# A change to a kernel

A Trainium2 kernel in raw Bass. Each change is traced through the code before it is run; then its result is given, and at the end why.

## The inputs

From the reference program:

~~~python
kernel_name = 'mk_prb_d2_jaxref_r4_2d12f4'
~~~

The reference program's inputs, by name, type and shape:

~~~text
L0_attn_x: float32 [1, 2048, 512]
L0_attn_Wqkv: float32 [512, 1536]
L0_attn_bqkv: float32 [1536]
L0_attn_Wo: float32 [512, 512]
L0_attn_bo: float32 [512]
L0_ffn_Wg: float32 [2, 512]
L0_ffn_W0a: float32 [1024, 512]
L0_ffn_b0a: float32 [1024]
L0_ffn_W0b: float32 [512, 1024]
L0_ffn_b0b: float32 [512]
L0_ffn_W1a: float32 [1024, 512]
L0_ffn_b1a: float32 [1024]
L0_ffn_W1b: float32 [512, 1024]
L0_ffn_b1b: float32 [512]
L1_attn_log_decay: float32 [16]
L1_attn_Wq: float32 [512, 512]
L1_attn_Wk: float32 [512, 512]
L1_attn_Wv: float32 [512, 512]
L1_attn_Wo: float32 [512, 512]
L1_attn_Wg1: float32 [512, 32]
L1_attn_Wg2: float32 [32, 512]
L1_attn_norm_w: float32 [512]
L1_ffn_w1: float32 [1408, 512]
L1_ffn_w2: float32 [1408, 512]
L1_ffn_w3: float32 [512, 1408]
~~~

## The kernel

This version passes the check below. Parts that the changes do not touch are left out, as marked.

~~~python
from contextlib import ExitStack
import numpy as np
import concourse.bass as bass
from concourse import mybir
F32 = mybir.dt.float32
F32R = mybir.dt.float32r
BF16 = mybir.dt.bfloat16
U32, I32 = mybir.dt.uint32, mybir.dt.int32
ALU = mybir.AluOpType
ACT = mybir.ActivationFunctionType
AX = mybir.AxisListType
P = 128
T = 2048
D = 512
KT = D // P
CH = 512
NCH = T // CH
NH = 16
HD = D // NH
HPG = P // HD
TT = CH // P
QT = T // P
NT = QT + 1
FH = 1024
# ... lines 25 to 28 left out
NEG = -1e30
class Stage:
# ... lines 31 to 38 left out
    def sb(self, name, shape, dt=F32):
        return self.stack.enter_context(self.nc.sbuf_tensor(f"{self.name}_{name}", shape, dt))
    def ps(self, name, shape):
        return self.stack.enter_context(self.nc.psum_tensor(f"{self.name}_{name}", shape, F32))
# ... lines 43 to 53 left out
class Chain:
    def __init__(self, eng, sem, base):
        self.eng, self.sem, self.base, self.n = eng, sem, base, 0
    def link(self, ins):
        self.n += 1
        ins.then_inc(self.sem, 1)
        self.eng.wait_ge(self.sem, self.base + self.n)
def wait_alone(pool, sem, value, passed):
    pool.wait_ge(sem, value)
# ... lines 63 to 75 left out
class WeightSplit:
    def __init__(self, st, width, pieces, depth=4, stage=None):
        if stage is None:
            stage = [st.sb(f"wstage{i}", [P, width])[:] for i in range(depth)]
        self.pieces, self.stage, self.depth = pieces, stage, len(stage)
        self.loaded = [st.sem(f"w_loaded{i}") for i in range(self.depth)]
        self.hi_done = st.sem("w_hi_done")
        self.lo_done = st.sem("w_lo_done")
    def load(self, eng, j):
        src, hi, lo = self.pieces[j]
        if j >= self.depth:
            eng.wait_ge(self.lo_done, j - self.depth + 1)
        eng.dma_start(self.stage[j % self.depth][:, 0:src.shape[-1]], src).then_inc(self.loaded[j % self.depth], 16)
    def load_all(self, eng):
        for j in range(len(self.pieces)):
            self.load(eng, j)
    def hi(self, act, j):
        src, hi, lo = self.pieces[j]
        act.wait_ge(self.loaded[j % self.depth], 16 * (j // self.depth + 1))
        act.activation(hi, self.stage[j % self.depth][:, 0:src.shape[-1]], ACT.Copy).then_inc(self.hi_done, 1)
    def hi_by(self, pool, j):
        src, hi, lo = self.pieces[j]
        pool.wait_ge(self.loaded[j % self.depth], 16 * (j // self.depth + 1))
        pool.tensor_copy(hi, self.stage[j % self.depth][:, 0:src.shape[-1]]).then_inc(self.hi_done, 1)
    def hi_all(self, act):
        for j in range(len(self.pieces)):
            self.hi(act, j)
    def lo(self, eng, j):
        src, hi, lo = self.pieces[j]
        eng.wait_ge(self.hi_done, j + 1)
        eng.tensor_tensor(lo, self.stage[j % self.depth][:, 0:src.shape[-1]], hi.bitcast(F32),
                          ALU.subtract).then_inc(self.lo_done, 1)
    def lo_all(self, eng):
        for j in range(len(self.pieces)):
            self.lo(eng, j)
    def wait(self, pe, n=None):
        pe.wait_ge(self.lo_done, len(self.pieces) if n is None else n)
class Quantizer:
    WIDTH = GH // 2
    PIECES = D * GH // P // WIDTH
    def __init__(self, st, weights):
# ... lines 117 to 123 left out
        self.cut, self.made, self.stored = st.sem("q_cut"), st.sem("q_made"), st.sem("q_stored")
    def run(self, pool):
        pieces = [0, 0]
        adds = [0]
        def step(ins):
            ins.then_inc(self.summed, 1)
            adds[0] += 1
            pool.wait_ge(self.summed, adds[0])
        def magnitude(out, x):
            step(pool.tensor_scalar(self.above[:], x, 0.0, 2.0, ALU.max, ALU.mult))
            step(pool.tensor_tensor(out, self.above[:], x, ALU.subtract))
        def add(acc, x):
            step(pool.tensor_tensor(acc, acc, x, ALU.add))
        def fold(buf, n):
            while n > 1:
                add(buf[:, 0:n // 2], buf[:, n - n // 2:n])
# ... lines 140 to 142 left out
        def load(src, k):
            pool.dma_start(self.raw[k % 2][:], pieces_of(src)[k]).then_inc(self.loaded[k % 2], 16)
            pieces[k % 2] += 1
        for j, (w_d, q_d, sums_d) in enumerate(self.weights):
            load(w_d, 0)
            load(w_d, 1)
            for k in range(self.PIECES):
                pool.wait_ge(self.loaded[k % 2], pieces[k % 2] * 16)
                if k == 0:
                    magnitude(self.below[:], self.raw[0][:])
                else:
                    magnitude(self.raw[k % 2][:], self.raw[k % 2][:])
                    add(self.below[:], self.raw[k % 2][:])
                if k + 2 < self.PIECES:
                    load(w_d, k + 2)
            load(w_d, 0)
            load(w_d, 1)
# ... lines 160 to 166 left out
            for i, half in enumerate((0.5, -0.5)):
                pool.tensor_scalar(self.thr[:, i:i + 1], self.total[:, 0:1], 1.0 / (D * GH), 1e-8, ALU.mult, ALU.add
                                   ).then_inc(self.thr_set, 1)
                pool.wait_ge(self.thr_set, 4 * j + 2 * i + 1)
                pool.tensor_scalar(self.thr[:, i:i + 1], self.thr[:, i:i + 1], half, None, ALU.mult
                                   ).then_inc(self.thr_set, 1)
                pool.wait_ge(self.thr_set, 4 * j + 2 * i + 2)
            for k in range(self.PIECES):
                n = j * self.PIECES + k
                pool.wait_ge(self.loaded[k % 2], pieces[k % 2] * 16)
                if n:
                    pool.wait_ge(self.made, n)
# ... lines 179 to 185 left out
                pool.tensor_tensor(self.out[:], self.above[:], self.below[:], ALU.subtract).then_inc(self.made, 1)
                pool.wait_ge(self.made, n + 1)
                pool.dma_start(pieces_of(q_d)[k], self.out[:].bitcast(F32)).then_inc(self.stored, 16)
                if k + 2 < self.PIECES:
                    load(w_d, k + 2)
        pool.wait_ge(self.stored, len(self.weights) * self.PIECES * 16)
def three_passes(pe, out, wh, wl, xh, xl, first, last):
    pe.matmul(out, wh, xh, start=first, stop=False)
    pe.matmul(out, wh, xl, start=False, stop=False)
    return pe.matmul(out, wl, xh, start=False, stop=last)
def rsqrt_newton(dve, chain, out, tmp, root, var, eps):
    chain.link(dve.reciprocal(out, root))
    newton_step(dve, chain, out, tmp, var, eps)
def newton_step(dve, chain, out, tmp, var, eps):
    chain.link(dve.tensor_tensor(tmp, out, out, ALU.mult))
    chain.link(dve.scalar_tensor_tensor(out=tmp, in0=var, scalar=eps, in1=tmp, op0=ALU.add, op1=ALU.mult))
    chain.link(dve.tensor_scalar(tmp, tmp, -0.5, 1.5, ALU.mult, ALU.add))
    chain.link(dve.tensor_tensor(out, out, tmp, ALU.mult))
class TokenNorm:
    LINKS = 5
    def __init__(self, st, x, xh, xl, ident, turned_out, eps, raw=None):
        self.raw = x if raw is None else raw
        self.x, self.xh, self.xl, self.ident, self.out, self.eps = x, xh, xl, ident, turned_out, eps
# ... lines 209 to 213 left out
        self.normed, self.turned = st.sem("ln_normed"), st.sem("ln_turned")
        self.xh_ready, self.xl_ready = st.sem("ln_xh_ready"), st.sem("ln_xl_ready")
    def stats(self, dve, c, arrived):
        for t in range(TT):
            arrived(t)
            if t == 0 and c:
                dve.wait_ge(self.counted, c * TT)
            dve.bn_stats(self.halves[:, t, :], self.raw[c % 2][:, t, :]).then_inc(self.halved, 1)
        for t in range(TT):
            dve.wait_ge(self.halved, c * TT + t + 1)
            dve.bn_aggr(self.mv[c % 2][:, t, :], self.halves[:, t, :]).then_inc(self.counted, 1)
    def take_root(self, act, c):
        act.wait_ge(self.counted, (c + 1) * TT)
        if c:
            act.wait_ge(self.newton, c * self.LINKS)
        act.activation(self.root[:], self.mv[c % 2][:, :, 1], ACT.Sqrt, bias=self.eps[:, 0:1]).then_inc(self.root_ready, 1)
    def normalize(self, dve, c):
        dve.wait_ge(self.root_ready, c + 1)
        if c:
            dve.wait_ge(self.normed, c * TT)
        chain = Chain(dve, self.newton, c * self.LINKS)
        rsqrt_newton(dve, chain, self.inv[:], self.tmp[:], self.root[:], self.mv[c % 2][:, :, 1], LN_EPS)
        assert chain.n == self.LINKS
        for t in range(TT):
            dve.tensor_scalar(self.x[c % 2][:, t, :], self.raw[c % 2][:, t, :], self.mv[c % 2][:, t, 0:1], self.inv[:, t:t + 1],
                              ALU.subtract, ALU.mult).then_inc(self.normed, 1)
    def turn(self, pe, c):
        if c:
            pe.wait_ge(self.xl_ready, c * KT)
        for t in range(TT):
# ... lines 244 to 258 stand in the diff
        self.cst = st.sb("cst", [P, 3, P])
        self.ident, self.neg_q = (st.sb(n, [P, P], BF16) for n in ("ident", "neg_q"))
        self.v_stored = st.sem("v_stored")
    @staticmethod
    def operands(t):
        return t[0:KROWS, 1, :].rearrange("p (h t) -> p h t", h=2)
def load_queries(eng, q, p, t, qh_d, ql_d, aq_d, arrived):
    rows = slice(p * 2 * HD, (p + 1) * 2 * HD)
    for b, q_d in enumerate((qh_d, ql_d, qh_d)):
        eng.dma_start(q[b * HD:(b + 1) * HD, :, t].bitcast(F32),
                      q_d[rows, t].rearrange("(h f) t -> f h t", h=2)).then_inc(arrived, 16)
    eng.dma_start(q[QROWS:SROWS, :, t].bitcast(F32),
                  aq_d[p * 8:p * 8 + 8, t].rearrange("(h r) t -> r h t", h=2)).then_inc(arrived, 16)
def load_keys(eng, k, p, t, kh_d, kl_d, ak_d, arrived):
    rows = slice(p * 2 * HD, (p + 1) * 2 * HD)
    for b, k_d in enumerate((kh_d, kh_d, kl_d)):
        eng.dma_start(k[b * HD:(b + 1) * HD, :, t].bitcast(F32),
                      k_d[rows, t].rearrange("(h f) t -> f h t", h=2)).then_inc(arrived, 16)
    eng.dma_start(k[QROWS:KROWS, :, t].bitcast(F32),
                  ak_d[p * 12:p * 12 + 12, t].rearrange("(h r) t -> r h t", h=2)).then_inc(arrived, 16)
LOADS = 4
# ... lines 280 to 294 stand in the diff
        wg, product = st.sb("wg", [P, 2, D]), st.sb("product", [P, D])
        wg_in, wg_ready, gated = st.sem("wg_in"), st.sem("wg_ready"), st.sem("gated")
        full = st.sb("full", [P, 4, CH])
        hi, lo = st.sb("hi", [P, 4, CH], F32R), st.sb("lo", [P, 4, CH], F32R)
        rounded = st.sb("rounded", [P, T], F32R)
        al_in, al_rounded, al_stored = st.sem("al_in"), st.sem("al_rounded"), st.sem("al_stored")
        acc = st.ps("acc", [P, 4, CH])
        turned = st.ps("turned", [P, KT, CH])
        b_in, ident_in, eps_set = st.sem("b_in"), st.sem("ident_in"), st.sem("eps_set")
        first_in = [st.sem(f"first_in{t}") for t in range(TT)]
        x_in = [st.sem(f"x_in{i}") for i in range(2)]
        made, taken = st.sem("made"), st.sem("taken")
        hi_ready, lo_ready = st.sem("hi_ready"), st.sem("lo_ready")
        xn_stored = [st.sem(f"xn_stored{i}") for i in range(2)]
        qk_stored = [st.sem(f"qk_stored{i}") for i in range(4)]
        v_stored = early.v_stored
        norm = TokenNorm(st, x, xh, xl, ident, turned, eps)
        bf_ready, pair_in = st.sem("bf_ready"), st.sem("pair_in")
        block = st.block()
        @block.sync
        def _(sp):
            def load_x(c):
                if c >= 2:
                    sp.wait_ge(norm.turned, (c - 1) * KT)
                    sp.wait_ge(gated, (c - 1) * TT)
                    sp.wait_ge(xn_stored[c % 2], 16)
                sp.dma_start(x[c % 2][:], rows_of(x_d, c)).then_inc(x_in[c % 2], 16)
# ... lines 322 to 327 stand in the diff
            load_x(1)
            for c in range(NCH):
                sp.wait_ge(norm.normed, (c + 1) * TT)
                sp.dma_start(rows_of(xn_d, c), x[c % 2][:]).then_inc(xn_stored[c % 2], 16)
                if c + 2 < NCH:
                    load_x(c + 2)
                for m in range(NQK):
                    sp.wait_ge(lo_ready, c * NQK + m + 1)
                    f = slice(m % KT * P, (m % KT + 1) * P)
                    for dst, src in ((qh_d, hi), (ql_d, lo)) if m < KT else ((kh_d, hi), (kl_d, lo)):
                        sp.dma_start(dst[f, c * CH:(c + 1) * CH], src[:, m % 4, :].bitcast(F32)
                                     ).then_inc(qk_stored[m % 4], 16)
                if c == 0:
                    sp.wait_ge(al_stored, len(alibi) * 16)
                sp.wait_ge(qk_stored[0], (c + 1) * 64)
                t = slice(c * CH, (c + 1) * CH)
                load_queries(sp, Early.operands(early.wah), 0, t, qh_d, ql_d, alibi[0][1], pair_in)
                load_keys(sp, Early.operands(early.wbh), 0, t, kh_d, kl_d, alibi[1][1], pair_in)
                sp.wait_ge(taken, (c + 1) * NP)
                sp.dma_start(rows_of(v_d, c), vb[:]).then_inc(v_stored, 16)
            for sem, n in [(xn_stored[i], NCH // 2) for i in range(2)] + [
                    (qk_stored[i], NCH * 2 * NQK // 4) for i in range(4)] + [
                    (pair_in, NCH * 2 * LOADS)]:
                sp.wait_ge(sem, n * 16)
        @block.tensor
        def _(pe):
# ... lines 354 to 378 stand in the diff
            def xn_high(c):
                if c >= 2:
# ... lines 381 to 407 stand in the diff
            def first_tile(t):
                dve.wait_ge(first_in[t], 16)
            def chunk_in(c):
                return lambda t: dve.wait_ge(x_in[c % 2], ((c + 1) // 2) * 16) if t == 0 else None
            def low(n):
# ... lines 413 to 465 stand in the diff
        def _(pool):
            ws.lo_all(pool)
            for j, (src, dst) in enumerate(alibi):
                rows = rounded[0:src.shape[0], :]
                pool.dma_start(rows.bitcast(F32), src).then_inc(al_in, 16)
                pool.wait_ge(al_in, 16 * j + 16)
                pool.tensor_copy(rows, rows.bitcast(F32)).then_inc(al_rounded, 1)
                pool.wait_ge(al_rounded, j + 1)
                pool.dma_start(dst, rows.bitcast(F32)).then_inc(al_stored, 16)
                pool.wait_ge(al_stored, 16 * j + 16)
QROWS, SROWS, KROWS = 3 * HD, 3 * HD + 4, 3 * HD + 6
MAIN = [(c, kt) for c in range(NCH) for kt in range(TT * (c + 1))]
UNITS = [(t, g) for t in range(QT) for g in range(t // TT + 1)]
NS = len(MAIN)
NPAIR = NH // 2
CHUNK_END = [sum(TT * (b + 1) for b in range(c + 1)) for c in range(NCH)]
RANKS_AT, PLACES_AT = NPAIR * NS - QT, NPAIR * NS - TT - 1
LEAD, FIRST_LEAD = 28, 12
MAX_LAG, MOVE_LAG = 1, 1
RING_BANKS, COPY_AT, SECOND_VALUES_AT = 7, 2, 16
def main_span(c, kt):
# ... lines 487 to 505 left out
class ScoreRing:
    def __init__(self):
# ... lines 508 to 516 left out
        for i, product in enumerate(self.order):
            pair = sorted((2 * i % RING_BANKS, (2 * i + 1) % RING_BANKS))
            self.banks[product] = pair
            self.freed[product] = [user.get(b) for b in pair]
            user.update({b: (*product, h) for h, b in enumerate(pair)})
        self.age = {product: i for i, product in enumerate(self.order)}
    def heads(self, product):
        return sorted(range(2), key=lambda h: self.age[self.freed[product][h][:2]] if self.freed[product][h] else -1)
    def score_done(self, g, h):
        return 2 * g + self.heads(("score", g)).index(h) + 1
    def parts(self, ring, product):
        low, high = self.banks[product]
        if high == low + 1:
            return [(slice(0, 2), ring[:, low:high + 1, :])]
        return [(slice(h, h + 1), ring[:, b:b + 1, :]) for h, b in enumerate((low, high))]
class Route:
    def __init__(self, st):
        self.diff = st.sb("diff", [P, QT])
        self.idx, self.take = st.sb("idx", [P, NT], U32), st.sb("take", [P, NT], U32)
        self.f0, self.f1, self.expert = st.sb("f0", [P, NT]), st.sb("f1", [P, NT]), st.sb("expert", [P, NT], I32)
class Router:
    PAD, PARTS, COLS = 16, 5, 3 * NT
    def __init__(self, st, rt, room, lanes, cst_d, out):
        self.rt, self.cst_d, self.out = rt, cst_d, out
        taken = [0]
        def take(n):
            taken[0] += n
            return room[:, taken[0] - n:taken[0]]
        self.cst = take(2 * P + NT + 1 + 2 * QT + P + NT)
        cuts = np.cumsum([0, P, P, NT + 1, QT, QT, P, NT])
        self.tri, self.ones, self.starts, self.token, self.tile, self.lane, self.dump = (
            self.cst[:, int(i):int(j)] for i, j in zip(cuts[:-1], cuts[1:]))
# ... lines 549 to 562 left out
    def load(self, eng):
        eng.dma_start(self.cst, self.cst_d).then_inc(self.cst_in, 16)
    def count(self, dve):
# ... lines 566 to 569 left out
        chain.link(dve.tensor_scalar(self.counts[:, 0, pad:], self.rt.diff[:], 0.0, None, ALU.is_ge))
        for i in range(self.PARTS - 1):
            shift = 2 ** i
            chain.link(dve.tensor_tensor(self.counts[:, i + 1, pad:], self.counts[:, i, pad:],
                                         self.counts[:, i, pad - shift:pad + QT - shift], ALU.add))
# ... lines 575 to 586 left out
    def places(self, dve):
# ... lines 588 to 598 left out
        chain.link(dve.tensor_scalar(rt.f1[:], rt.f0[:], -1.0, 1.0, ALU.mult, ALU.add))
        chain.link(dve.tensor_copy(rt.expert[:], rt.f1[:]))
        chain.link(dve.tensor_reduce(self.base, rt.f0[:], AX.X, ALU.add))
        chain.link(dve.tensor_scalar(self.base, self.base, float(P), None, ALU.mult))
        chain.link(dve.tensor_tensor(self.place, self.token, rank, ALU.subtract))
        chain.link(dve.tensor_scalar(self.place, self.place, self.base, None, ALU.add))
# ... lines 605 to 614 left out
        whole = self.passed[:, :, 0:NT]
        dve.tensor_tensor(tiles, whole, by_tile(self.tile, NT), ALU.mult).then_inc(self.placed, 1)
        dve.tensor_scalar(lanes, whole, self.token[:, 0:1], None, ALU.mult).then_inc(self.placed, 1)
        dve.tensor_copy(ones, whole).then_inc(self.placed, 1)
# ... lines 619 to 635 left out
def attention_stage(nc, early, aq_d, ak_d, qh_d, ql_d, kh_d, kl_d, v_d, att_d, sum_d, rt, route_d, w, ahead, ternary):
    with Stage(nc, "att") as st:
        ident, neg_q, neg_q32, neg_k = early.ident, early.neg_q, early.cst[:, 1, :], early.cst[:, 2, :]
# ... lines 639 to 643 left out
        turned = st.sb("turned", [P, P])
        split = turned[:].rearrange("p (t a h) -> p a h t", t=TT, h=2)[:, 0:2]
        rows = [st.sb(f"rows{i}", [P, TT, HD]) for i in range(2)]
        att = st.sb("att", [P, 2, CH])
        warm = st.sb("warm", [P, 1])
# ... lines 649 to 661 left out
        NG, NN = NPAIR * NS, NPAIR * NCH
        ws = WeightSplit(st, FH, ahead, 2)
# ... lines 664 to 669 left out
        def move_rows(eng, n, heads=(0, 1)):
            p, c = divmod(n, NCH)
            eng.wait_ge(rows_ready, n + 1)
            for h in heads:
                to = qs[p % 2][SROWS:SROWS + 2, h, c * CH:(c + 1) * CH].bitcast(F32).rearrange("a (t b q) -> a t b q", t=TT, q=HD)
                for b in range(P // HD):
                    eng.dma_start(to[:, :, b, :], rows[n % 2][b * HD + h:b * HD + h + 3:2, :, :]).then_inc(row_in[n % 2], 16)
        def moved_at(n):
            made = step_of_unit(min(last_unit_of(n) + (MAX_LAG if last_unit_of(n) >= FIRST_LEAD else 0), NG - 1))
# ... lines 679 to 690 left out
        first, late, whole = slice(0, T - CH), slice(T - CH, T), slice(0, T)
        keys_ahead, keys_behind = slice(0, T // 2), slice(T // 2, T)
        @block.sync
        def _(sp):
            def store(p, c):
                n = p * NCH + c
                sp.wait_ge(copied, n + 1)
                for h in range(2):
                    o, s = (HD, 0) if h == 0 else (2 * HD, 3 * HD)
                    sp.dma_start(att_d[(p * 2 + h) * HD:(p * 2 + h + 1) * HD, c * CH:(c + 1) * CH],
                                 att[o:o + HD, c % 2, :]).then_inc(stored[c % 2], 16)
                    sp.dma_start(sum_d[p * 2 + h:p * 2 + h + 1, c * CH:(c + 1) * CH], att[s:s + 1, c % 2, :]
                                 ).then_inc(stored[c % 2], 16)
            sp.wait_ge(early.v_stored, NCH * 16)
# ... lines 705 to 730 left out
        def _(pe):
            def wait_freed(product, h):
# ... lines 733 to 810 left out
        def _(act):
            def copy_out(p, c):
# ... lines 813 to 816 left out
                act.activation(att[:, c % 2, :], outp[:], ACT.Copy).then_inc(copied, 1)
# ... lines 818 to 837 left out
        def _(dve):
            def over_heads(table, hs):
                return table.rearrange("p (a c) -> p a c", a=1).to_broadcast([P, hs.stop - hs.start, P])
            def take(v):
# ... lines 842 to 844 left out
                if masked_by_vector(v):
                    for hs, banks in rg.parts(ring, ("unit", v)):
                        block = banks[:, :, width - P:width]
                        last = dve.tensor_tensor(block, block, over_heads(neg_q32, hs), ALU.add)
# ... lines 849 to 853 left out
            def mask(g):
                off, _ = main_span(*MAIN[g % NS])
                for i, h in enumerate(rg.heads(("score", g))):
                    block = ring[:, rg.banks["score", g][h], off:off + P]
                    dve.wait_ge(scored, 2 * g + i + 1)
                    dve.tensor_tensor(block, block, neg_k, ALU.add).then_inc(masked, 1)
            def finish_max(n, link):
                c = n % NCH
                if link == 0:
# ... lines 863 to 865 left out
                    ins = dve.tensor_reduce(negmax[:], maxes[:, :, c * TT:(c + 1) * TT, 0:c + 1], AX.X, ALU.max, negate=True)
                else:
                    dve.wait_ge(max_step, n * MAX_LINKS + link)
                if link == 1:
                    ins = dve.tensor_copy(split[:, 0].bitcast(F32R), negmax[:])
                if link == 2:
                    ins = dve.tensor_tensor(split[:, 1].bitcast(F32R), negmax[:], split[:, 0], ALU.subtract)
                if link == 3:
                    if n >= 2:
                        dve.wait_ge(row_in[n % 2], n // 2 * ROW_MOVES)
                    dve.transpose(rows[n % 2][:].rearrange("p t q -> p (t q)"), turned[:]).then_inc(rows_ready, 1)
                else:
                    ins.then_inc(max_step, 1)
            dve.wait_ge(turned_set, 1)
            last_units = {last_unit_of(n): n for n in range(NN)}
            for kind, n in rg.order:
# ... lines 882 to 891 left out
                if (kind, n) == ("score", RANKS_AT - 1):
                    dve.wait_ge(summed, (NPAIR - 1) * NS)
                    dve.wait_ge(ws.lo_done, len(ahead))
# ... lines 895 to 902 left out
        def _(pool):
            pool.memset(turned[:], 0.0).then_inc(turned_set, 1)
            for i in range(2):
                pool.memset(vs[i][:].rearrange("p t (a b) -> p t a b", b=HD)[:, :, 0:4:3, :], 1.0).then_inc(ones_set, 1)
# ... lines 907 to 912 left out
            pool.wait_ge(early.v_stored, NCH * 16)
# ... lines 914 to 919 left out
def attention_constants():
    i, j = np.arange(P)[:, None], np.arange(P)[None, :]
    cst = np.stack([np.eye(P), np.where(j > i, NEG, 0.0), np.where(i > j, NEG, 0.0)], axis=1).astype(np.float32)
    slope = np.float32([1.0 / 2 ** (h / 2) for h in range(NH)])
    hi = (slope.view(np.uint32) & np.uint32(0xFFFFF000)).view(np.float32)
# ... lines 925 to 934 left out
class ExpertWeights:
    def __init__(self, st, early, carried, up_d, down_d, wo_d):
# ... lines 937 to 940 left out
        def pieces(e):
# ... lines 942 to 949 left out
def projection_stage(nc, w, rt, xg, spread_d, xn_d, x_d, att_d, sum_d, out_d):
# ... lines 951 to 954 left out
    with Stage(nc, "proj") as st:
# ... lines 956 to 959 left out
        acc = st.ps("acc", [P, 4, D])
        wide = [st.ps(f"wide{i}", [P, KT, HC]) for i in range(2)]
        ws = WeightSplit(st, FH, w.second, 3)
# ... lines 963 to 965 left out
        hi_ready, lo_ready = st.sem("hi_ready"), st.sem("lo_ready")
        made, added, stored = st.sem("made"), st.sem("added"), w.x1a_stored
# ... lines 968 to 975 left out
        def _(sp):
            def load_att(n):
                if n >= 2:
                    sp.wait_ge(lo_ready, 2 * (n - 1))
# ... lines 980 to 999 left out
        def _(pe):
# ... lines 1001 to 1013 left out
            for n in range(NHC):
                for t in range(PER):
# ... lines 1016 to 1019 left out
                    for k in range(KT):
                        if t == 0 and k % 2 == 0:
                            pe.wait_ge(lo_ready, 2 * n + k // 2 + 1)
                        last = three_passes(pe, acc[:, i % 4, :], ath[n % 2][:, k, s], atl[n % 2][:, k, s],
                                            w.woh[:, k, :], w.wol[:, k, :], k == 0, k == KT - 1)
                    last.then_inc(made, 1)
# ... lines 1026 to 1030 left out
        def _(act):
# ... lines 1032 to 1036 left out
            for n in range(NHC):
                if n >= 2:
                    act.wait_ge(made, (n - 1) * PER)
                for i, ks in enumerate(HALVES):
                    act.wait_ge(scaled, 2 * n + i + 1)
                    act.activation(ath[n % 2][:, ks, :], at[n % 2][:, ks, :], ACT.Copy).then_inc(hi_ready, 1)
# ... lines 1043 to 1047 left out
        def _(dve):
            def scale(n):
                dve.wait_ge(at_in[n % 2], (n // 2 + 1) * 16)
                for i, ks in enumerate(HALVES):
                    dve.wait_ge(widened, 2 * n + i + 1)
                    dve.tensor_tensor(at[n % 2][:, ks, :], at[n % 2][:, ks, :], wide[n % 2][:, ks, :], ALU.mult).then_inc(scaled, 1)
            def low(n):
                for i, ks in enumerate(HALVES):
                    dve.wait_ge(hi_ready, 2 * n + i + 1)
                    dve.tensor_tensor(atl[n % 2][:, ks, :], at[n % 2][:, ks, :], ath[n % 2][:, ks, :].bitcast(F32),
                                      ALU.subtract).then_inc(lo_ready, 1)
            dve.memset(inv[:], 1.0).then_inc(cleared, 1)
            dve.tensor_scalar(rt.take[:], rt.idx[:], float(T - 1), None, ALU.min).then_inc(clamped, 1)
# ... lines 1061 to 1065 left out
            for n in range(NHC):
# ... lines 1067 to 1070 left out
                for t in range(PER):
                    i = n * PER + t
                    dve.wait_ge(made, i + 1)
                    dve.tensor_tensor(y[:, i % 4, :], y[:, i % 4, :], acc[:, i % 4, :], ALU.add).then_inc(added, 1)
# ... lines 1075 to 1084 left out
def experts_stage(nc, w, rt, xg, carried, next_d, ident, ba_d, bb_d, bo_d, xn_d, x1a_d, x1_d):
    HT, WQ_AT = FT // 2, range(2, 2 + 3 * KT, 3)
    with Stage(nc, "moe") as st:
# ... lines 1088 to 1095 left out
        ba_in, b_in, ba_ready, b_ready = (st.sem(n) for n in ("ba_in", "b_in", "ba_ready", "b_ready"))
# ... lines 1097 to 1100 left out
        x_turned, xh_ready, xl_ready = st.sem("x_turned"), st.sem("xh_ready"), st.sem("xl_ready")
# ... lines 1102 to 1107 left out
        def _(sp):
            sp.dma_start(ba[:], ba_d).then_inc(ba_in, 16)
            for dst, src in ((bb, bb_d), (bo, bo_d)):
                sp.dma_start(dst[:], src).then_inc(b_in, 16)
            wq_d, cst_d, ld_f_d = next_d
            sp.dma_start(carried.dist[:], cst_d[:, 0:P]).then_inc(next_in, 16)
            sp.dma_start(carried.ld_f[:], ld_f_d).then_inc(next_in, 16)
# ... lines 1115 to 1120 left out
        def _(pe):
            def expert_cols(weights, e, a):
                return weights[:, bass.ds(e, 1), a:a + CH].rearrange("p a n -> p (a n)")
            def products(out, xh, xl, weights_h, weights_l, e, a, first, last):
                wh, wl = expert_cols(weights_h, e, a), expert_cols(weights_l, e, a)
# ... lines 1126 to 1128 left out
            def x_turn(j):
                if j >= 2:
                    pe.wait_ge(gathered[j % 2], j // 2 * 16)
                if j:
                    pe.wait_ge(xl_ready, j)
# ... lines 1134 to 1136 left out
            def up_half(j, half, e):
                if half == 0:
                    pe.wait_ge(xl_ready, j + 1)
# ... lines 1140 to 1182 left out
        def _(act):
            def x_high(j):
# ... lines 1185 to 1187 left out
                act.activation(xth[j % 2][:], xt[:], ACT.Copy).then_inc(xh_ready, 1)
# ... lines 1189 to 1193 left out
            def h_high(j, half):
# ... lines 1195 to 1197 left out
                act.activation(hth[:, half], ht[:, half], ACT.Copy).then_inc(hh_ready, 1)
# ... lines 1199 to 1203 left out
            for j in range(NT):
# ... lines 1205 to 1211 left out
                if j in WQ_AT:
                    k = WQ_AT.index(j)
                    act.wait_ge(wq_in, (k + 1) * 16)
                    act.activation(carried.h[:, k, :], wq_raw[:], ACT.Copy).then_inc(wq_high, 1)
        @block.vector
        def _(dve):
            def x_low(j):
                dve.wait_ge(xh_ready, j + 1)
                dve.tensor_tensor(xtl[j % 2][:], xt[:], xth[j % 2][:].bitcast(F32), ALU.subtract).then_inc(xl_ready, 1)
            def select(j):
                if j:
                    dve.wait_ge(z_ready, 2 * j)
                dve.scalar_tensor_tensor(out=bsel[:].rearrange("p a n -> p (a n)"), in0=ba[:, 0, :], scalar=rt.f0[:, j:j + 1],
                                         in1=ba[:, 1, :], op0=ALU.mult, op1=ALU.add).then_inc(selected, 1)
            def z_half(j, half):
# ... lines 1227 to 1231 left out
                dve.tensor_tensor(z[:, half, :], up[:, half, :], bsel[:, half, :], ALU.add).then_inc(z_ready, 1)
            def mix(j, half):
                dve.wait_ge(gelued, 2 * j + half + 1)
                dve.wait_ge(relued, 2 * j + half + 1)
                dve.scalar_tensor_tensor(out=g[:, half, :], in0=g[:, half, :], scalar=rt.f0[:, j:j + 1],
                                         in1=r[:, half, :], op0=ALU.mult, op1=ALU.add).then_inc(mixed, 1)
            def h_low(j, half):
                dve.wait_ge(hh_ready, 2 * j + half + 1)
                dve.tensor_tensor(htl[:, half], ht[:, half], hth[:, half].bitcast(F32), ALU.subtract).then_inc(hl_ready, 1)
            def down_bias(j):
                if j:
                    dve.wait_ge(based, j)
                dve.scalar_tensor_tensor(out=bdn[:], in0=bb[:, 0, :], scalar=rt.f0[:, j:j + 1],
                                         in1=bb[:, 1, :], op0=ALU.mult, op1=ALU.add).then_inc(bdn_ready, 1)
            def finish(j):
                dve.wait_ge(downed, j + 1)
                dve.wait_ge(based, j + 1)
                dve.tensor_tensor(y[j % 3][:], y[j % 3][:], down[:, j % 2, :], ALU.add).then_inc(added, 1)
# ... lines 1250 to 1331 left out
class Kept:
    def __init__(self, st):
        self.up = [st.sb(f"up{i}", [P, GT, KT, P], F32R) for i in range(2)]
        self.xh, self.xl = st.sb("xh", [P, KT, CH], F32R), st.sb("xl", [P, KT, CH], F32R)
# ... lines 1336 to 1342 left out
    def load(self, eng, w_d, i, f, arrived):
        eng.dma_start(self.up[i][:, f].bitcast(F32), w_d[i][:, f * P:(f + 1) * P].rearrange("(k p) n -> p k n", p=P)
                      ).then_inc(arrived, 16)
LATE = [(0, GT - 1)] + [(1, f) for f in range(2 * KT, GT)]
GLU_CHUNKS = [NCH - 1] + list(range(NCH - 1))
def glu_stage(nc, kept, w1_d, w2_d, w3_d, xh_d, xl_d, resid_d, out_d):
    LOAD = 3
    with Stage(nc, "glu") as st:
        w1, w2 = kept.up
        w3 = st.sb("w3", [P, GT, D], F32R)
        xh = [kept.xh, st.sb("xh1", [P, KT, CH], F32R)]
        xl = [kept.xl, st.sb("xl1", [P, KT, CH], F32R)]
# ... lines 1355 to 1363 left out
        hi_ready, lo_ready, downed = st.sem("hi_ready"), st.sem("lo_ready"), st.sem("downed")
# ... lines 1365 to 1372 left out
        def load_x(eng, c, par):
            eng.dma_start(xh[par][:].bitcast(F32), tok(feat(xh_d), c)).then_inc(x_in[par], 16)
            eng.dma_start(xl[par][:].bitcast(F32), tok(feat(xl_d), c)).then_inc(x_in[par], 16)
# ... lines 1376 to 1478 left out
class Ring:
# ... lines 1480 to 1493 left out
    def made(self, kind, c, n=0):
        return self.at[kind, c, n] + 1
    def taken(self, kind, c, n=0):
# ... lines 1497 to 1501 left out
def lightning_stage(nc, kept, carried, up_d, cst_d, w_d, wg1_d, wg2_d, decay_p_d, norm_w_d, x_d, zh_d, zl_d, out_d):
    with Stage(nc, "lin") as st:
        NC = 3 * P + HD + KT * P + P + 1
        cst = st.sb("cst", [P, NC])
        at = np.cumsum([0, P, P, P, HD, KT * P, P, 1])
        dist, ld_f = carried.dist[:], carried.ld_f
        causal, cpos, diag, msel, spread, ident, kpos = (cst[:, a:b] for a, b in zip(at[:-1], at[1:]))
        names = ("q", "k", "v", "o")
        wh, wl = {}, {}
# ... lines 1511 to 1518 left out
        eps = st.sb("eps", [P, 1])
# ... lines 1520 to 1523 left out
        xh, xl = kept.xh, kept.xl
# ... lines 1525 to 1537 left out
        pieces = {n: [(w_d[n][k * P:(k + 1) * P, :], wh[n][:, k, :], wl[n][:, k, :]) for k in range(KT)] for n in names}
        pieces["g1"] = [(wg1_d[k * P:(k + 1) * P, :], g1h[:, k, :], g1l[:, k, :]) for k in range(KT)]
        ws = WeightSplit(st, D, [p for n in order for p in pieces[n]],
                         stage=[y[:, t, :] for t in range(TT)] + [
                             kd[:, g].rearrange("p t f -> p (t f)") for g in range(KT)])
        norm = TokenNorm(st, [x, x], [xh, xh], [xl, xl], ident, None, eps)
# ... lines 1544 to 1553 left out
        made, taken = st.sem("made"), {e: st.sem(f"taken_{e}") for e in ("act", "dve")}
        qd_ready = st.sem("qd_ready")
        o_made, updated, fresh_ready, state_ready = (st.sem(n) for n in ("o_made", "updated", "fresh_ready", "state_ready"))
        gated, squared, ms_made = st.sem("gated"), st.sem("squared"), st.sem("ms_made")
        root_ready, newton = st.sem("root_ready"), st.sem("newton")
        normed, hi_ready, lo_ready = st.sem("normed"), st.sem("hi_ready"), st.sem("lo_ready")
# ... lines 1560 to 1563 left out
        def bank(kind, c, n=0):
# ... lines 1565 to 1610 left out
        def _(pe):
# ... lines 1612 to 1639 left out
            def spread_inverses(c):
                pe.wait_ge(newton, (c + 1) * LINKS)
                pe.wait_ge(score_taken, (c + 1) * NI)
                for g in range(KT):
                    rows = slice(g * HD, (g + 1) * HD)
# ... lines 1645 to 1656 left out
            def gates(c):
                wait_taken(pe, "gk", c)
                if c:
                    pe.wait_ge(score_taken, c * NI)
                    pe.wait_ge(normed, c * KT)
                for g in range(KT):
                    rows = slice(g * HD, (g + 1) * HD)
                    last = pe.matmul(wide[:, g, :], g2[rows, :], gk[rows, :], start=True, stop=True)
                last.then_inc(gate_made, 1)
            def scores(c, t):
# ... lines 1667 to 1673 left out
                for g in range(KT):
                    for h in range(HPG):
                        rows = slice(h * HD, (h + 1) * HD)
# ... lines 1677 to 1760 left out
        def _(act):
# ... lines 1762 to 1770 left out
            def take_root(c):
                act.wait_ge(ms_made, c + 1)
                act.activation(root[:], mean_sq[:], ACT.Sqrt, bias=eps[:, 0:1]).then_inc(root_ready, 1)
            def high(c):
                if c:
                    act.wait_ge(made, rg.made("out", c - 1, TT - 1))
                for g in range(KT):
                    act.wait_ge(normed, c * KT + g + 1)
                    act.activation(ogh[g], og[:, g, :], ACT.Copy).then_inc(hi_ready, 1)
# ... lines 1780 to 1784 left out
            def norm_high(c):
                if c:
                    act.wait_ge(z_stored, c * 32)
                for t in range(TT):
                    rows = arrived(act, "norm", c, t).rearrange("p (k n) -> p k n", n=P)
# ... lines 1790 to 1844 left out
        def _(dve):
# ... lines 1846 to 1852 left out
            def normalize(c):
                dve.wait_ge(spread_made, c + 1)
                for g in range(KT):
                    dve.scalar_tensor_tensor(out=og[:, g, :], in0=og[:, g, :], scalar=nw[:, g:g + 1],
                                             in1=wide[:, g, :], op0=ALU.mult, op1=ALU.mult).then_inc(normed, 1)
                for g in range(KT):
                    dve.wait_ge(hi_ready, c * KT + g + 1)
                    dve.tensor_tensor(ogl[:, g, :], og[:, g, :], ogh[g].bitcast(F32),
                                      ALU.subtract).then_inc(lo_ready, 1)
            def first_tile(t):
                dve.wait_ge(first_in[t], 16)
            def chunk_in(c):
                return lambda t: dve.wait_ge(x_in, c * 16) if t == 0 else None
# ... lines 1866 to 1869 left out
                    dve.tensor_tensor(xl[:, :, s], arrived(dve, "norm", c, t).rearrange("p (k n) -> p k n", n=P),
                                      xh[:, :, s].bitcast(F32), ALU.subtract).then_inc(taken["dve"], 1)
            def add_output(c, ts=range(TT)):
# ... lines 1873 to 1876 left out
                to = x if c == NCH - 1 else y
# ... lines 1878 to 1975 left out
def build(nc, i, out):
# ... lines 1977 to 1985 left out
    with Stage(nc, "carried") as cs:
        carried = Carried(cs)
        with Stage(nc, "route") as st:
            rt, early = Route(st), Early(st)
# ... lines 1990 to 2048 left out
~~~

## The check

Each version is built for the chip and then run in the instruction-level simulator with its race detector on. The run must end, and the outputs must be finite and agree with the reference within bounds. A version can fail by a data race, a semaphore race, a deadlock, NaN or inf, wrong values, a read of memory that it has not written, or a refusal by the build. The simulator fills memory that was never written with NaN and refuses most reads of bytes that still belong to an earlier tile. The race detector takes semaphore waits and drains, with what follows from them, as order. Queue order serves between TensorE's matmuls and transposes, except in the row-tile case below; on another engine it does not order a compute instruction's write after an earlier compute instruction's read, whatever the distance. It also counts as data races, when nothing orders them, two engines on one PSUM bank and 32-partition quadrant, reads included; two matmuls from different row tiles of one tiling mode into one bank and quadrant; and two Pool instructions in which different Q7 cores both read or both write the same 16 partitions, the cores being counted from each operand's start partition. A wait on an engine's compute instruction covers its earlier compute instructions. Most reads of SBUF or PSUM bytes last written under another tensor's name are refused, padding included.

## Change 1, to the kernel above

~~~diff
--- before.py
+++ after.py
@@ -244,15 +244,18 @@
             pe.wait_ge(self.normed, c * TT + t + 1)
             for k in range(KT):
                 ins = pe.transpose(self.out[:, k, t * P:(t + 1) * P], self.x[c % 2][:, t, k * P:(k + 1) * P], self.ident)
-                if t == TT - 1:
+                if k == KT - 1 if c == 0 else t == TT - 1:
                     ins.then_inc(self.turned, 1)
-    def high(self, act, c, k):
-        act.wait_ge(self.turned, c * KT + k + 1)
-        act.activation(self.xh[c % 2][:, k, :], self.out[:, k, :], ACT.Copy).then_inc(self.xh_ready, 1)
-    def low(self, dve, c, k):
-        dve.wait_ge(self.xh_ready, c * KT + k + 1)
-        dve.tensor_tensor(self.xl[c % 2][:, k, :], self.out[:, k, :], self.xh[c % 2][:, k, :].bitcast(F32),
-                          ALU.subtract).then_inc(self.xl_ready, 1)
+    @staticmethod
+    def part(t, c, i):
+        return t[:, :, i * P:(i + 1) * P] if c == 0 else t[:, i, :]
+    def high(self, act, c, i):
+        act.wait_ge(self.turned, c * KT + i + 1)
+        act.activation(self.part(self.xh[c % 2], c, i), self.part(self.out, c, i), ACT.Copy).then_inc(self.xh_ready, 1)
+    def low(self, dve, c, i):
+        dve.wait_ge(self.xh_ready, c * KT + i + 1)
+        dve.tensor_tensor(self.part(self.xl[c % 2], c, i), self.part(self.out, c, i),
+                          self.part(self.xh[c % 2], c, i).bitcast(F32), ALU.subtract).then_inc(self.xl_ready, 1)
 class Early:
     def __init__(self, st):
         self.wah, self.wbh = st.sb("wah", [P, 2, KT * FH], F32R), st.sb("wbh", [P, 2, KT * FH], F32R)
@@ -280,15 +283,16 @@
 def normed_qkv_stage(nc, early, carried, w_d, bqk_d, bv_d, x_d, cst_d, wg_d, diff, xn_d, qh_d, ql_d, kh_d, kl_d, v_d, alibi):
     NQK, NP = 2 * KT, 2 * KT + TT
     STATS_AT, ROOT_AT, NORM_AT, GATES_AT, TURN_AT, HIGH_AT, LOW_AT = 0, 1, 2, 4, 5, 6, 7
+    FIRST = [*range(NQK, NP), *range(NQK)]
+    STATS_FIRST, NORM_FIRST, TURN_FIRST, HIGH_FIRST, LOW_FIRST = 2, 4, 7, 4, 8
     with Stage(nc, "qkv") as st:
         vb = st.sb("vb", [P, TT, D])
         wh, wl = st.sb("wh", [P, KT, 2 * D], F32R), st.sb("wl", [P, KT, 2 * D], F32R)
         thirds = [(slice(j * D, (j + 1) * D), k) for j in range(3) for k in range(KT)]
-        ws = WeightSplit(st, D, [(w_d[k * P:(k + 1) * P, s], wh[:, k, s], wl[:, k, s]) for s, k in thirds[:2 * KT]]
-                         + [(w_d[k * P:(k + 1) * P, s], carried.h[:, k, :], carried.l[:, k, :]) for s, k in thirds[2 * KT:]],
-                         len(thirds))
+        ws = WeightSplit(st, D, [(w_d[k * P:(k + 1) * P, s], carried.h[:, k, :], carried.l[:, k, :]) for s, k in thirds[2 * KT:]]
+                         + [(w_d[k * P:(k + 1) * P, s], wh[:, k, s], wl[:, k, s]) for s, k in thirds[:2 * KT]], len(thirds))
         bqk, bv = st.sb("bqk", [P, NQK]), st.sb("bv", [P, D])
-        ident, eps = early.cst[:, 0, :], st.sb("eps", [P, 1])
+        ident, eps, warm = early.cst[:, 0, :], st.sb("eps", [P, 1]), st.sb("warm", [P, 1])
         x = [st.sb(f"x{i}", [P, TT, D]) for i in range(2)]
         xh, xl = ([t[:, 0, i * KT * CH:(i + 1) * KT * CH].rearrange("p (k t) -> p k t", k=KT) for i in range(2)]
                   for t in (early.wah, early.wbh))
@@ -322,6 +326,8 @@
             for t in range(TT):
                 sp.dma_start(x[0][:, t, :], rows_of(x_d, 0)[:, t, :]).then_inc(first_in[t], 16)
             sp.dma_start(early.cst[:], cst_d).then_inc(ident_in, 16)
+            for j in range(KT, len(ws.pieces)):
+                ws.load(sp, j)
             sp.dma_start(bqk[:], bqk_d).then_inc(b_in, 16)
             sp.dma_start(bv[:], bv_d).then_inc(b_in, 16)
             sp.dma_start(wg[:], wg_d).then_inc(wg_in, 16)
@@ -354,25 +360,28 @@
             pe.wait_ge(ident_in, 16)
             norm.turn(pe, 0)
             for c in range(NCH):
-                pe.wait_ge(norm.xl_ready, (c + 1) * KT)
-                for m in range(NP):
-                    n = c * NP + m
-                    if c == 0 and m % KT == 0:
-                        ws.wait(pe, m + KT)
+                if c:
+                    pe.wait_ge(norm.xl_ready, (c + 1) * KT)
+                for i, m in enumerate(FIRST if c == 0 else range(NP)):
+                    n = c * NP + i
+                    if c == 0 and i < TT:
+                        pe.wait_ge(norm.xl_ready, i + 1)
+                    if c == 0 and i % KT == 0:
+                        ws.wait(pe, i + KT)
                     if n >= 4:
                         pe.wait_ge(taken, n - 3)
                     for k in range(KT):
                         edge = (k == 0, k == KT - 1)
                         if m < NQK:
                             s = slice(m * P, (m + 1) * P)
-                            last = three_passes(pe, acc[:, m % 4, :], wh[:, k, s], wl[:, k, s],
+                            last = three_passes(pe, acc[:, i % 4, :], wh[:, k, s], wl[:, k, s],
                                                 xh[c % 2][:, k, :], xl[c % 2][:, k, :], *edge)
                         else:
                             s = slice((m - NQK) * P, (m - NQK + 1) * P)
-                            last = three_passes(pe, acc[:, m % 4, :], xh[c % 2][:, k, s], xl[c % 2][:, k, s],
+                            last = three_passes(pe, acc[:, i % 4, :], xh[c % 2][:, k, s], xl[c % 2][:, k, s],
                                                 carried.h[:, k, :], carried.l[:, k, :], *edge)
                     last.then_inc(made, 1)
-                    if c + 1 < NCH and m == TURN_AT:
+                    if c + 1 < NCH and i == (TURN_AT if c else TURN_FIRST):
                         norm.turn(pe, c + 1)
         @block.scalar
         def _(act):
@@ -381,27 +390,28 @@
                     act.wait_ge(made, (c - 1) * NP)
                 for k in range(KT):
                     norm.high(act, c, k)
-            ws.load_all(act)
             act.wait_ge(eps_set, 1)
-            ws.hi(act, 0)
-            ws.hi(act, 1)
+            act.activation(warm[:], eps[:], ACT.Sqrt)
+            for j in range(KT):
+                ws.load(act, j)
             norm.take_root(act, 0)
-            ws.hi(act, 2)
-            ws.hi(act, 3)
+            for j in range(KT):
+                ws.hi(act, j)
             xn_high(0)
             for j in range(KT, len(ws.pieces)):
                 ws.hi(act, j)
+            norm.take_root(act, 1)
             for c in range(NCH):
                 for m in range(NQK):
                     n = c * NQK + m
-                    act.wait_ge(taken, c * NP + m + 1)
+                    act.wait_ge(taken, c * NP + m + 1 + (0 if c else TT))
                     if n >= 4:
                         act.wait_ge(qk_stored[m % 4], n // 4 * 32)
                     act.activation(hi[:, m % 4, :], full[:, m % 4, :], ACT.Copy).then_inc(hi_ready, 1)
                     if c + 1 < NCH:
-                        if m == ROOT_AT:
+                        if c and m == ROOT_AT:
                             norm.take_root(act, c + 1)
-                        if m == HIGH_AT:
+                        if m == (HIGH_AT if c else HIGH_FIRST):
                             xn_high(c + 1)
         @block.vector
         def _(dve):
@@ -413,53 +423,70 @@
                 dve.wait_ge(hi_ready, n + 1)
                 dve.tensor_tensor(lo[:, n % 4, :], full[:, n % 4, :], hi[:, n % 4, :].bitcast(F32),
                                   ALU.subtract).then_inc(lo_ready, 1)
-            def gates(c):
-                for t in range(TT):
-                    n = c * TT + t
-                    dve.wait_ge(norm.normed, n + 1)
-                    if n:
-                        dve.wait_ge(gated, n)
-                    dve.tensor_tensor_reduce(out=product[:], in0=x[c % 2][:, t, :], in1=wg[:, 0, :], scale=1.0, scalar=0.0,
-                                             op0=ALU.mult, op1=ALU.add, accum_out=diff[:, n:n + 1]).then_inc(gated, 1)
+            def gate(n):
+                c, t = divmod(n, TT)
+                dve.wait_ge(norm.normed, n + 1)
+                if n:
+                    dve.wait_ge(gated, n)
+                dve.tensor_tensor_reduce(out=product[:], in0=x[c % 2][:, t, :], in1=wg[:, 0, :], scale=1.0, scalar=0.0,
+                                         op0=ALU.mult, op1=ALU.add, accum_out=diff[:, n:n + 1]).then_inc(gated, 1)
+            def whole(c, m):
+                n = c * NQK + m
+                if n >= 4:
+                    dve.wait_ge(lo_ready, n - 3)
+                dve.tensor_scalar(full[:, m % 4, :], acc[:, (m if c else m + TT) % 4, :], bqk[:, m:m + 1],
+                                  float(HD) ** -0.5 if m < KT else 1.0, ALU.add, ALU.mult).then_inc(taken, 1)
+                if m:
+                    low(n - 1)
+            def value(c, t):
+                dve.tensor_tensor(vb[:, t, :], acc[:, (NQK + t if c else t) % 4, :], bv[:], ALU.add).then_inc(taken, 1)
             dve.memset(eps[:], LN_EPS).then_inc(eps_set, 1)
             norm.stats(dve, 0, first_tile)
             norm.normalize(dve, 0)
-            for k in range(KT):
-                norm.low(dve, 0, k)
+            for i in range(TT):
+                norm.low(dve, 0, i)
+            dve.wait_ge(wg_in, 16)
+            dve.tensor_tensor(wg[:, 0, :], wg[:, 0, :], wg[:, 1, :], ALU.subtract).then_inc(wg_ready, 1)
+            dve.wait_ge(wg_ready, 1)
+            dve.wait_ge(b_in, 32)
+            for i, m in enumerate(FIRST):
+                dve.wait_ge(made, i + 1)
+                if i < TT:
+                    value(0, i)
+                else:
+                    whole(0, m)
+                if i == STATS_FIRST:
+                    norm.stats(dve, 1, chunk_in(1))
+                if i == NORM_FIRST:
+                    norm.normalize(dve, 1)
+                if i >= LOW_FIRST:
+                    norm.low(dve, 1, i - LOW_FIRST)
+                if i == NP - 1:
+                    low(NQK - 1)
+                if NORM_FIRST < i <= NORM_FIRST + TT:
+                    gate(i - NORM_FIRST - 1)
             dve.wait_ge(ident_in, 16)
             for i, t in enumerate((early.ident, early.neg_q)):
                 dve.tensor_copy(t[:], early.cst[:, i, :]).then_inc(bf_ready, 1)
-            dve.wait_ge(wg_in, 16)
-            dve.tensor_tensor(wg[:, 0, :], wg[:, 0, :], wg[:, 1, :], ALU.subtract).then_inc(wg_ready, 1)
-            dve.wait_ge(wg_ready, 1)
-            gates(0)
-            dve.wait_ge(b_in, 32)
-            for c in range(NCH):
+            for c in range(1, NCH):
                 for m in range(NP):
                     dve.wait_ge(made, c * NP + m + 1)
                     if m < NQK:
-                        n = c * NQK + m
-                        if n >= 4:
-                            dve.wait_ge(lo_ready, n - 3)
-                        dve.tensor_scalar(full[:, m % 4, :], acc[:, m % 4, :], bqk[:, m:m + 1],
-                                          float(HD) ** -0.5 if m < KT else 1.0,
-                                          ALU.add, ALU.mult).then_inc(taken, 1)
-                        if m:
-                            low(n - 1)
+                        whole(c, m)
                     else:
-                        t = m - NQK
-                        if t == 0:
+                        if m == NQK:
                             low(c * NQK + NQK - 1)
-                            if c:
-                                dve.wait_ge(v_stored, c * 16)
-                        dve.tensor_tensor(vb[:, t, :], acc[:, m % 4, :], bv[:], ALU.add).then_inc(taken, 1)
+                            dve.wait_ge(v_stored, c * 16)
+                        value(c, m - NQK)
+                    if c == 1 and 0 < m <= TT:
+                        gate(TT + m - 1)
                     if c + 1 < NCH:
                         if m == STATS_AT:
                             norm.stats(dve, c + 1, chunk_in(c + 1))
                         if m == NORM_AT:
                             norm.normalize(dve, c + 1)
-                        if m == GATES_AT:
-                            gates(c + 1)
+                        if GATES_AT < m <= GATES_AT + TT:
+                            gate((c + 1) * TT + m - GATES_AT - 1)
                         if LOW_AT <= m < LOW_AT + KT:
                             norm.low(dve, c + 1, m - LOW_AT)
         @block.gpsimd
~~~

### Trace

1. Hunks in order.
 - TokenNorm.turn: in chunk 0 `turned` is incremented per token tile (k == KT-1), otherwise per k at t == TT-1. `high`/`low` use `part`: columns of token tile i for c == 0, feature block i otherwise.
 - Stage head: FIRST = [8..11, 0..7]; new *_FIRST constants; `ws` pieces reordered with carried (value) first; new `warm` [P,1].
 - sync: loads of pieces KT..11 move to sp after cst.
 - PE: chunk 0 runs m in FIRST order, bank i % 4, per-tile waits on xl_ready, `turn(1)` after i == 7.
 - ACT: warm Sqrt; loads of pieces 0..3; root 0; hi 0..3; xn_high(0); hi 4..11; root 1; `taken` offset TT in chunk 0; xn_high(1) at m == 4.
 - DVE: gate per tile, `whole`, `value`, a chunk-0 loop, chunks 1..3 with gates spread.

2. Turned counts. Python parses `k == KT - 1 if c == 0 else t == TT - 1` as a conditional expression. For c == 0 there are 4 increments, one per t; for others 4, one per k. Totals stay c*KT. In chunk 0, `turned` ≥ i+1 covers all k of tile i, since PE completes in program order.

3. Does the chunk-0 transposition collide in PSUM? `turned` is [P, KT, CH], so `out[:, k, :]` is bank k and tile t fills columns t*128.. of every bank. In turn(0), PE issues tile 0 into banks 0..3, then tile 1 into banks 0..3 again. ACT's `high(0, 0)` waits only `turned >= 1`, then reads `self.out[:, :, 0:128]`, which touches all four banks on all quadrants. Meanwhile PE waits `normed >= t+1` with t = 1 and transposes into bank 0, with no wait on ACT. Does anything order ACT's read after tile 3's transposes?

4. ACT's order in program: `for j in range(KT): ws.hi(act, j)`, then `xn_high(0)` -> `act.wait_ge(self.turned, 0*4 + 0 + 1)`. PE's turn(0) waits `ident_in` 16 and `normed` 1..4. DVE issues the four normalize instructions back to back; ACT's hi(0..3) waits for weight DMAs. Nothing links hi(3) with PE's transposes of tiles 1..3. PE's write of tile 1 in bank 0 is therefore unordered with ACT's read of bank 0, columns 0..127. In the old version, `turned` for k came at t == TT-1, with all bank-k writes done when bank k was read. The new one gives up this separation.

5. Could the weight waits in hi(0..3) make it ordered? `hi` waits `loaded[j]` 16, a DMA from ACT's own queue; it does not depend on PE. For this pair the detector counts only semaphore waits and drains, with what follows from them, so timing does not help. The other direction does not help either: PE turn(0) for t = 1 waits only `pe.wait_ge(self.normed, 2)` (`if c:` skips xl_ready). DVE normalize 0 is not after ACT's high. Thus two engines on one bank × quadrant are unordered. The Trainium skill's PSUM page says such a pair, even at disjoint columns of the bank, raises PSUM_COLLISION with no arbitration. The check counts it as a data race.

6. The same question for DVE `low(0, 0)`: it waits `xh_ready` 1 and reads `out[:, :, 0:128]`, four banks, while ACT's `high(0, 1)` waits only `turned` 2 and reads `out[:, :, 128:256]`, the same four banks. Two readers on one bank and quadrant, which count too. Formerly low(0) read bank 0 and high(1) read bank 1. Here no wait in `high(0, 1)` covers low(0, 0); this is a second conflict on every schedule, since xh_ready 1 is followed directly on ACT by high 1.

7. Remaining places. Weight order: PE ws.wait(i + KT) for i = 0, 4, 8 gives 4, 8, 12. Pieces 0..3 are carried, used by i 0..3; pieces 4..7 are q columns 0..511, for m 0..3; pieces 8..11 are k columns, for m 4..7. That matches. Depth is 12, so `load` on sp has no lo_done wait and each slot has its own semaphore.

8. acc banks in chunk 0: i % 4. m = 0 is i = 4, bank 0; `whole` reads (m + TT) % 4 = m % 4. Value t reads bank t. Chunk 1 starts at n = 12, bank 0; PE waits taken n-3 = 9, which is i = 8, bank 0. Closed.

9. ACT `taken` for c == 0: m + 1 + 4, the (m+5)-th take, which is whole(0, m). For c ≥ 1, c*12 + m + 1 fits.

10. Deadlock look. `take_root(act, 1)` waits `counted` 8 from stats(1) at DVE i = 2 and `newton` 5. DVE at i = 2 needs made 3, which needs lo_done 4 and xl_ready 3; Pool makes lo after ACT's hi, earlier in ACT's order. stats(1) needs x_in[1] from `load_x(1)` on sp, with no wait. normalize(1) at i = 4 waits root_ready 2: made 5 needs lo_done 8, from hi(7), before root 1. Then DVE runs low(0) at i = 5, m = 1, waiting hi_ready 1 from ACT on taken 5; free. PE turn(1) at i = 7 waits xl_ready 4 and normed. ACT's xn_high(1) at m = 4 waits turned 5 and follows taken 9 (i = 8). DVE's low(1, 0) at i = 8 sits after `whole(0, 4)`, which waits lo_ready 1, and low(3), which waits hi_ready 4. Then it waits xh_ready 5; ACT reaches m = 4 on taken 9, already given. No cycle. DVE i = 9..11 run low(1, 1..3), total xl_ready 8, which PE waits for at c = 1.

11. Gates: gate(0..3) at i = 5..8, gate(4) at c = 1, m = 1 through gate(7) at m = 4; gate(8) at m = 5. load_x(2) waits gated 4. stats(2) at c = 1, m = 0 needs x_in[0], after gate(3); fine. load_x(3) waits gated 8 and stats(3) comes at c = 2; no cycle. `warm` reads eps after eps_set, is written once and never read. Chunk 0's vb write precedes the v store through `taken` 12.

12. Weighing. The index, semaphore and order counts close. The fault is chunk 0's split by token tile, which leaves transposes of tile t+1, ACT's high and DVE's low on the same four banks with no semaphore between. The race exists in the first chunk on every schedule as far as ordering goes, earlier than anything else found. The forecast is a data race by PSUM bank conflict.

Verdict before the run: it fails with a data race (chance of passing: 4 in 100).

### Result

The version failed with a data race.

~~~text
PsumBankConflict: PSUM bank conflict (core 0): Activation READ(qkv_turned) and the earlier PE WRITE(qkv_turned) both use PSUM bank 4, partitions 0-31, and nothing orders them: the earlier instruction is PE instruction #9 and engine Activation is only synchronized with PE instructions through #4.
Prior Instruction I-247 :  PE Matmult wait:S[qkv_ln_normed]>=3 out=[dt.float32@qkv_turned_set+256:[[2048, 128], [1, 128]]] in=[dt.float32@route_cst_set:[[384, 128], [1, 128]], dt.float32@qkv_x0_set+1024:[[2048, 128], [1, 128]]] start_tensor_calc=True stop_tensor_calc=True is_transpose=True tile_size=(128, 128) tile_position=(0, 0) 
Current Instruction I-968 : ACT Activation wait:S[qkv_ln_turned]>=1 out=[dt.float32r@route_wah_set:[[8192, 128], [512, 4], [1, 128]]] in=[dt.float32@qkv_turned_set:[[2048, 128], [512, 4], [1, 128]], 0, 1, 0] func=ActivationFunctionType.Copy  update:S[qkv_ln_xh_ready]++1
~~~

## Trying a fix

Steps 3 to 6 found it: tile 2's transpose (PE #9, `normed` 3) and ACT's read after `turned` 1 (PE #4) share bank 4. Each token tile needs its own bank. Separately, `gate(3)` after `norm.low(dve, 1, 0)` closes a wait cycle through `load_x(2)`; it must come first.

~~~diff
--- before.py
+++ after.py
@@ -244,5 +244,6 @@
             pe.wait_ge(self.normed, c * TT + t + 1)
             for k in range(KT):
-                ins = pe.transpose(self.out[:, k, t * P:(t + 1) * P], self.x[c % 2][:, t, k * P:(k + 1) * P], self.ident)
+                b, s = (t, k) if c == 0 else (k, t)
+                ins = pe.transpose(self.out[:, b, s * P:(s + 1) * P], self.x[c % 2][:, t, k * P:(k + 1) * P], self.ident)
                 if k == KT - 1 if c == 0 else t == TT - 1:
                     ins.then_inc(self.turned, 1)
@@ -250,10 +251,13 @@
     def part(t, c, i):
         return t[:, :, i * P:(i + 1) * P] if c == 0 else t[:, i, :]
+    def bank(self, c, i):
+        held = self.out[:, i, :]
+        return held.rearrange("p (k n) -> p k n", n=P) if c == 0 else held
     def high(self, act, c, i):
         act.wait_ge(self.turned, c * KT + i + 1)
-        act.activation(self.part(self.xh[c % 2], c, i), self.part(self.out, c, i), ACT.Copy).then_inc(self.xh_ready, 1)
+        act.activation(self.part(self.xh[c % 2], c, i), self.bank(c, i), ACT.Copy).then_inc(self.xh_ready, 1)
     def low(self, dve, c, i):
         dve.wait_ge(self.xh_ready, c * KT + i + 1)
-        dve.tensor_tensor(self.part(self.xl[c % 2], c, i), self.part(self.out, c, i),
+        dve.tensor_tensor(self.part(self.xl[c % 2], c, i), self.bank(c, i),
                           self.part(self.xh[c % 2], c, i).bitcast(F32), ALU.subtract).then_inc(self.xl_ready, 1)
 class Early:
@@ -460,10 +464,10 @@
                 if i == NORM_FIRST:
                     norm.normalize(dve, 1)
+                if NORM_FIRST < i <= NORM_FIRST + TT:
+                    gate(i - NORM_FIRST - 1)
                 if i >= LOW_FIRST:
                     norm.low(dve, 1, i - LOW_FIRST)
                 if i == NP - 1:
                     low(NQK - 1)
-                if NORM_FIRST < i <= NORM_FIRST + TT:
-                    gate(i - NORM_FIRST - 1)
             dve.wait_ge(ident_in, 16)
             for i, t in enumerate((early.ident, early.neg_q)):
~~~

Tile t now fills only bank t, so `turned` i+1 covers every write of the bank that `high` and `low` read, and `turn(1)` still waits `xl_ready` 4. The gate order frees the chain `gated` 4, `load_x(2)`, `qk_stored[0]` 32, ACT's m = 4, `xh_ready` 5. Bank layout and the four-block view of xh agree in shape. Left-out lines and an ordering miss in later chunks are the remaining risk, judged small. Chance of passing: 87 in 100.

The patched version passed the check.

The pass confirms the patched version as a whole. The run did not test the bank layout and the gate order apart, so the cycle is proven by reading only; nor was the patched version run on a chip. The patch cures the bank conflict and keeps the hand-over per token tile. By reading, the cycle could also be cut on SP, by issuing `load_x(2)` after the m = 0 stores.

## Why change 1 failed

The columns are disjoint, but the check's rule, which the PSUM page of the Trainium skill shares, goes by bank and 32-partition quadrant. In the original kernel `turned` rose only at `t == TT - 1`, after every write to the bank being read.

The second fault, found by reading and not run, falls under another rule: a queue issues in order, so a wait also holds back every later instruction on that queue, here the stores, and whatever waits for them. The original kernel issued `gates(0)` whole, before DVE's chunk loop and so before any `low` of chunk 1. That kept the count behind `load_x(2)` out of such a cycle.

A chip would be exposed to the first fault too: the page reports PSUM_COLLISION and wrong reads for such overlap, measured even on disjoint columns. Whether the two overlap in time there is not run.

The trace in hindsight. The forecast was right. Steps 3 to 5 decided it. Step 6's second conflict, `low(0, 0)` against `high(0, 1)`, is likely real (not run) and gone in the patched version, where they read different banks.

Step 10's "No cycle" is false, as is step 12's claim that the "order counts close". ACT's m = 4 needs more than `taken` 9: it also waits for `qk_stored[0]` 32. SP stores m = 0 only after `load_x(2)`, which needs `gated` 4. DVE issues `gate(3)` at i = 8 after `low(1, 0)`, which needs `xh_ready` 5, given after ACT's m = 4. That closes a cycle (not run). The patched version issues `gate(3)` first.

To carry over. When the unit handed from TensorE to a PSUM reader changes from a bank to a column block, check which banks later writes touch, not only which columns. When the increments that a load waits for move later, as `gated` does here, follow whatever the issuing queue holds behind that wait, here its stores, into the cycle too.
